# A change to a kernel

A Trainium2 kernel in Tile for eight cores. Each change is traced through the code before it is run; then its result is given, and at the end why.

## The inputs

From the reference program:

~~~python
kernel_name = 'mk_adaln_d2_jaxref_r8_e86b7f'
~~~

The reference program's inputs, by name, type and shape, before any split over the cores:

~~~text
L0_attn_x: bfloat16 [8, 1024, 128]
L0_attn_Wq: bfloat16 [512, 128]
L0_attn_Wk: bfloat16 [512, 128]
L0_attn_Wv: bfloat16 [1024, 128]
L0_ffn_w_q: bfloat16 [128, 2048]
L0_ffn_bn_gamma: bfloat16 [2048]
L0_ffn_bn_beta: bfloat16 [2048]
L0_ffn_keys: bfloat16 [8, 32, 2, 128]
L0_ffn_down_embed: bfloat16 [1024, 128]
L0_ffn_up_embed: bfloat16 [1024, 128]
L0_c: bfloat16 [8, 128]
L0_wmod: bfloat16 [128, 768]
L1_attn_W_qkva: bfloat16 [384, 128]
L1_attn_gamma: bfloat16 [128]
L1_ffn_W_r: bfloat16 [128, 128]
L1_ffn_W_k: bfloat16 [128, 128]
L1_ffn_W_v: bfloat16 [128, 128]
L1_ffn_mu_r: bfloat16 [128]
L1_ffn_mu_k: bfloat16 [128]
L1_c: bfloat16 [8, 128]
L1_wmod: bfloat16 [128, 768]
~~~

## The kernel

This version passes the check below.

~~~python
import concourse.bass as bass
import concourse.tile as tile
from concourse import mybir
from concourse.masks import make_identity
FT = mybir.ActivationFunctionType
OP = mybir.AluOpType
AX = mybir.AxisListType
ET = mybir.EngineType
f32 = mybir.dt.float32
bf16 = mybir.dt.bfloat16
f16 = mybir.dt.float16
i32 = mybir.dt.int32
PSUM = bass.MemoryType.PSUM
ALL = [list(range(8))]
LN_EXP = "natural_log_exp_and_others"
def input_shard_spec():
    core = ("core_a", "core_b", "hbm")
    return {
        "L0_attn_x": (core, None, None),
        "L0_c": (core, None),
        "L1_c": (core, None),
    }
def kernel(tc: tile.TileContext, ins: dict, outs: list) -> None:
    nc = tc.nc
    V, S, G, P = nc.vector, nc.scalar, nc.gpsimd, nc.tensor
    out = outs[0]
    with (
        tc.tile_pool(name="const", bufs=1) as cp,
        tc.tile_pool(name="work", bufs=2) as wp,
        tc.tile_pool(name="psA", bufs=2, space=PSUM) as psA,
        tc.tile_pool(name="psB", bufs=2, space=PSUM) as psB,
        tc.tile_pool(name="psC", bufs=2, space=PSUM) as psC,
    ):
        def T(shape, dt, name, tag=None):
            return cp.tile(shape, dt, name=name, tag=tag or name)
        def W(shape, dt, name, bufs=2):
            return wp.tile(shape, dt, name=name, bufs=bufs)
        def A(shape=(128, 1024), dt=f32):
            return psA.tile(list(shape), dt, name="pA")
        def B(shape=(128, 512), dt=f32):
            return psB.tile(list(shape), dt, name="pB")
        def C(shape=(128, 512), dt=f32):
            return psC.tile(list(shape), dt, name="pC")
        def load(name, shape, src, eng):
            t = T(shape, bf16, name)
            eng.dma_start(out=t[:], in_=src)
            return t
        def flat(ap):
            return ap.rearrange("p a b -> p (a b)")
        def mid(ap, shape):
            return ap.unsqueeze(1).to_broadcast(shape)
        sy, sc_, gp = nc.sync, nc.scalar, nc.gpsimd
        x = load("x", [128, 8, 128], ins["L0_attn_x"][0].rearrange("(c p u) d -> p c u d", p=128, u=2), sy)
        c0 = load("c0", [128, 1], ins["L0_c"].rearrange("a k -> k a"), sc_)
        wm0 = load("wm0", [128, 768], ins["L0_wmod"][:, :], sc_)
        wq = load("wq", [128, 4, 128], ins["L0_attn_Wq"].rearrange("(g p) d -> p g d", p=128), sy)
        wk = load("wk", [128, 4, 128], ins["L0_attn_Wk"].rearrange("(g p) d -> p g d", p=128), sy)
        wv = load("wv", [128, 8, 128], ins["L0_attn_Wv"].rearrange("(g p) d -> p g d", p=128), sc_)
        S.preload_act_table_set(LN_EXP)
        ident = T([128, 128], bf16, "ident")
        make_identity(nc, ident[:])
        fq = load("fq", [128, 2048], ins["L0_ffn_w_q"][:, :], sy)
        dn = load("dn", [128, 8, 128], ins["L0_ffn_down_embed"].rearrange("(c p) d -> p c d", p=128), sy)
        keys = load("keys", [32, 8, 2, 128], ins["L0_ffn_keys"].rearrange("h k s d -> k h s d"), sy)
        gam = load("gam", [128, 16], ins["L0_ffn_bn_gamma"].rearrange("(c p) -> p c", p=128), sy)
        bet = load("bet", [128, 16], ins["L0_ffn_bn_beta"].rearrange("(c p) -> p c", p=128), sy)
        iotx = T([128, 16, 32], i32, "iotx")
        G.iota(iotx[:], pattern=[[0, 16], [1, 32]], base=0, channel_multiplier=0)
        up = T([128, 32, 128], bf16, "up")
        for k in range(4):
            gp.dma_start(out=up[k * 32:(k + 1) * 32], in_=ins["L0_ffn_up_embed"].rearrange("(i j) d -> j i d", j=32))
        c1 = load("c1", [128, 1], ins["L1_c"].rearrange("a k -> k a"), sy)
        wm1 = load("wm1", [128, 768], ins["L1_wmod"][:, :], sy)
        wa = load("wa", [128, 3, 128], ins["L1_attn_W_qkva"].rearrange("(c p) d -> p c d", p=128), sy)
        gm1 = load("gm1", [128, 1], ins["L1_attn_gamma"].rearrange("(p a) -> p a", a=1), sy)
        wst = T([128, 3, 128], bf16, "wst")
        for k, n in enumerate(("L1_ffn_W_r", "L1_ffn_W_k", "L1_ffn_W_v")):
            sy.dma_start(out=wst[:, k, :], in_=ins[n][:, :])
        mur = load("mur", [128, 1], ins["L1_ffn_mu_r"].rearrange("(p a) -> p a", a=1), sy)
        muk = load("muk", [128, 1], ins["L1_ffn_mu_k"].rearrange("(p a) -> p a", a=1), sy)
        eps = T([128, 1], f32, "eps")
        V.memset(eps[:], 1e-5)
        one1 = T([128, 1], f32, "one1")
        V.memset(one1[:], 1.0)
        c43 = T([128, 1], f32, "c43")
        V.memset(c43[:], 43.0)
        def rsqrt(dst, v, n):
            y, a = W([128, n], f32, "rs_y"), W([128, n], f32, "rs_a")
            V.tensor_scalar(y[:].bitcast(i32), v.bitcast(i32), -0.5, float(0x5F3759DF), OP.mult, OP.add)
            for k in range(3):
                V.tensor_tensor(a[:], y[:], y[:], OP.mult)
                V.scalar_tensor_tensor(a[:], a[:], -0.5, v, OP.mult, OP.mult)
                V.scalar_tensor_tensor(dst if k == 2 else y[:], a[:], 1.5, y[:], OP.add, OP.mult)
        def ln_coef(src, t0, n):
            st, mv = W([128, n, 6], f32, "ln_st"), W([128, n, 2], f32, "ln_mv")
            rs, nb = W([128, n], f32, "ln_rs"), W([128, n], f32, "ln_nb")
            for t in range(n):
                V.bn_stats(st[:, t, :], src[:, t0 + t, :])
                V.bn_aggr(mv[:, t, :], st[:, t, :])
            S.activation(rs[:], mv[:, :, 1], FT.Ln, bias=eps[:])
            S.activation(rs[:], rs[:], FT.Exp, scale=-0.5)
            V.scalar_tensor_tensor(nb[:], mv[:, :, 0], -1.0, rs[:], OP.mult, OP.mult)
            return rs, nb
        def normalize(dst, src, t0, n, rs, nb, on_act):
            for t in range(n):
                if on_act(t):
                    S.activation(dst[:, t0 + t, :], src[:, t0 + t, :], FT.Identity, bias=nb[:, t:t + 1], scale=rs[:, t:t + 1])
                else:
                    V.tensor_scalar(dst[:, t0 + t, :], src[:, t0 + t, :], rs[:, t:t + 1], nb[:, t:t + 1], OP.mult, OP.add)
        def mod_columns(c, wm, name):
            cf, sg = W([128, 1], f32, "cf"), W([128, 1], f32, "sg")
            V.tensor_copy(cf[:], c[:])
            S.activation(sg[:], cf[:], FT.Exp, scale=-1.0)
            V.tensor_scalar(sg[:], sg[:], 1.0, None, OP.add)
            V.reciprocal(sg[:], sg[:])
            rep = T([128, 128], bf16, name + "r", "mrep")
            V.tensor_tensor(sg[:], sg[:], cf[:], OP.mult)
            V.tensor_copy(rep[:], sg[:].to_broadcast([128, 128]))
            pc, mc = B(), T([128, 6], f32, name + "c")
            for k in range(6):
                P.matmul(pc[:, k:k + 1], wm[:, k * 128:(k + 1) * 128], rep[:, 0:1], start=True, stop=True)
            V.tensor_copy(mc[:], pc[:, 0:6])
            V.tensor_scalar(mc[:, 1:5:3], mc[:, 1:5:3], 1.0, None, OP.add)
            clamp(mc[:, 2:6:3], 2)
            return rep, mc
        def clamp(g, n):
            lo, hi = W([128, 128], f32, "cl_lo"), W([128, 128], f32, "cl_hi")
            V.tensor_scalar(lo[:, :n], g, -0.25, None, OP.min)
            V.scalar_tensor_tensor(hi[:, :n], g, 0.25, lo[:, :n], OP.max, OP.subtract)
            V.scalar_tensor_tensor(hi[:, :n], g, 0.0, hi[:, :n], OP.is_ge, OP.mult)
            V.tensor_tensor(g, hi[:, :n], lo[:, :n], OP.add)
        def mod_rows(rep, wm, blocks, name):
            pb = B()
            for i, k in enumerate(blocks):
                P.matmul(pb[:, i * 128:(i + 1) * 128], rep[:], wm[:, k * 128:(k + 1) * 128], start=True, stop=True)
            n = len(blocks)
            mf, mb = T([128, n, 128], f32, name + "f", "mrowf"), T([128, n, 128], bf16, name + "b")
            V.tensor_copy(flat(mf[:]), pb[:, 0:n * 128])
            for i, k in enumerate(blocks):
                if k in (1, 4):
                    V.tensor_scalar(mf[:, i, :], mf[:, i, :], 1.0, None, OP.add)
                if k in (2, 5):
                    clamp(mf[:, i, :], 128)
            V.tensor_copy(flat(mb[:]), flat(mf[:]))
            return mb
        def fold(mc, k, name):
            L = T([128, 128], bf16, name)
            V.tensor_scalar(L[:], ident[:], mc[:, k:k + 1], None, OP.mult)
            V.tensor_scalar(L[0:1, :], L[0:1, :], mc[0:1, k:k + 1], None, OP.subtract)
            V.tensor_copy(L[:, 0:1], mc[:, k - 1:k])
            return L
        def vcopy(d, s):
            V.tensor_copy(d, s)
        def scopy(d, s):
            S.copy(d, s)
        def transpose4(pool, dst, src, t0, n, evac):
            pt = pool((128, 512), src.dtype)
            for t in range(n):
                P.transpose(pt[:, t * 128:(t + 1) * 128], src[:, t0 + t, :], ident[:])
            evac(flat(dst[:, t0:t0 + n, :]), pt[:, 0:n * 128])
        rep0, mc0 = mod_columns(c0, wm0, "m0")
        xh, h1T = T([128, 8, 128], bf16, "xh"), T([128, 8, 128], bf16, "h1T", "hs")
        wqT, wkT = T([128, 4, 128], bf16, "wqT", "rlu"), T([128, 4, 128], bf16, "wkT", "ka")
        transpose4(C, wqT, wq, 0, 4, scopy)
        transpose4(C, wkT, wk, 0, 4, scopy)
        for t0 in (0, 4):
            rs, nb = ln_coef(x, t0, 4)
            normalize(xh, x, t0, 4, rs, nb, lambda t: t % 2 == 1)
            transpose4(B, h1T, xh, t0, 4, lambda d, s: V.tensor_scalar(d, s, mc0[:, 1:2], mc0[:, 0:1], OP.mult, OP.add))
        V.memset(xh[:, :, 0:1], 1.0)
        h1f = flat(h1T[:])
        QT, KT = T([128, 4, 1024], bf16, "QT"), T([128, 4, 1024], bf16, "KT")
        def project(w, dst, g, q, evac, pool):
            pq = pool()
            P.matmul(pq[:], w[:, g, :], h1f[:, q * 512:(q + 1) * 512], start=True, stop=True)
            evac(dst[:, g, q * 512:(q + 1) * 512], pq[:])
        project(wkT, KT, 0, 0, vcopy, C)
        project(wqT, QT, 0, 0, scopy, C)
        project(wkT, KT, 0, 1, vcopy, C)
        La = fold(mc0, 1, "La")
        dga = T([128, 128], bf16, "dga")
        V.tensor_scalar(dga[:], ident[:], mc0[:, 2:3], None, OP.mult)
        tw = T([128, 8, 128], bf16, "tw", "xn")
        wvx = T([128, 8, 129], bf16, "wvx")
        V.memset(wvx[:, :, 128:129], 0.0)
        V.memset(wvx[0:1, :, 128:129], 1.0)
        def value_weights_a(h0):
            pw = B()
            for h in range(4):
                P.matmul(pw[:, h * 128:(h + 1) * 128], wv[:, h0 + h, :], dga[:], start=True, stop=True)
            V.tensor_copy(flat(tw[:, h0:h0 + 4, :]), pw[:])
        def value_weights_b(h0):
            pw = B()
            P.matmul(pw[:], La[:], flat(tw[:, h0:h0 + 4, :]), start=True, stop=True)
            V.tensor_copy(wvx[:, h0:h0 + 4, 0:128], pw[:].rearrange("p (a b) -> p a b", a=4))
        Lt = fold(mc0, 4, "Lt")
        fx, fxT = T([128, 2048], bf16, "fx"), T([128, 16, 128], bf16, "fxT")
        dnT, dnx = T([128, 8, 128], bf16, "dnT", "o1"), T([128, 1024], bf16, "dnx")
        kT = T([128, 16, 32], bf16, "kT")
        def prep_fx(k):
            pg = B()
            P.matmul(pg[:], Lt[:], fq[:, k * 512:(k + 1) * 512], start=True, stop=True)
            V.tensor_copy(fx[:, k * 512:(k + 1) * 512], pg[:])
        def prep_fxT(k0):
            pg = B()
            for k in range(4):
                P.matmul(pg[:, k * 128:(k + 1) * 128], fq[:, (k0 + k) * 128:(k0 + k + 1) * 128], Lt[:], start=True, stop=True)
            V.tensor_copy(flat(fxT[:, k0:k0 + 4, :]), pg[:])
        def prep_dnx(k):
            pg = B()
            P.matmul(pg[:], Lt[:], flat(dnT[:])[:, k * 512:(k + 1) * 512], start=True, stop=True)
            V.tensor_copy(dnx[:, k * 512:(k + 1) * 512], pg[:])
        def prep_kT(s):
            pk = B((128, 512), bf16)
            for h in range(8):
                P.transpose(pk[:, h * 32:(h + 1) * 32], keys[:, h, s, :], ident[0:32, 0:32])
            V.tensor_copy(kT[:, s * 8:(s + 1) * 8, :], pk[:, 0:256].rearrange("p (a b) -> p a b", a=8))
        late = {}
        def prep_up():
            mb = mod_rows(rep0, wm0, (5,), "m0")
            for k in range(4):
                V.tensor_tensor(up[:, k * 8:(k + 1) * 8, :], up[:, k * 8:(k + 1) * 8, :], mid(mb[:, 0, :], [128, 8, 128]), OP.mult)
        def prep_l1_cols():
            late["rep1"], late["mc1"] = mod_columns(c1, wm1, "m1")
        def prep_l1_rows():
            late["mb1"] = mod_rows(late["rep1"], wm1, (0, 1, 5), "m1")
        waT, wT = T([128, 3, 128], bf16, "waT"), T([128, 3, 128], bf16, "wT")
        wsc, wvg = T([128, 4, 128], bf16, "wsc"), T([128, 128], bf16, "wvg")
        def prep_wa():
            gs = T([128, 1], f32, "gs")
            V.tensor_scalar(gs[:], gm1[:], float(128 ** 0.5), None, OP.mult)
            transpose4(B, waT, wa, 0, 3, lambda d, s: V.tensor_scalar(d, s, gs[:], None, OP.mult))
        def prep_wT():
            transpose4(B, wT, wst, 0, 3, vcopy)
            mus = T([128, 4], f32, "mus")
            V.tensor_copy(mus[:, 0:1], mur[:])
            V.tensor_copy(mus[:, 2:3], muk[:])
            V.tensor_scalar(mus[:, 1:2], mur[:], -1.0, 1.0, OP.mult, OP.add)
            V.tensor_scalar(mus[:, 3:4], muk[:], -1.0, 1.0, OP.mult, OP.add)
            for k in range(4):
                V.tensor_scalar(wsc[:, k, :], wT[:, k // 2, :], mus[:, k:k + 1], None, OP.mult)
            V.tensor_tensor(wvg[:], wT[:, 2, :], late["mb1"][:, 2, :], OP.mult)
        iot = T([128, 32, 128], f16, "iot")
        def prep_iota(k):
            V.tensor_copy(iot[:, k * 8:(k + 1) * 8, :], iotx[:, 0, k * 8:(k + 1) * 8].unsqueeze(2).to_broadcast([128, 8, 128]))
        x2 = T([128, 8, 128], f32, "x2")
        xh2, xT = T([128, 8, 128], bf16, "xh2"), T([128, 8, 128], bf16, "xT")
        def ln2(t0, on_act):
            rs, nb = ln_coef(x2, t0, 4)
            normalize(xh2, x2, t0, 4, rs, nb, on_act)
            V.memset(xh2[:, t0:t0 + 4, 0:1], 1.0)
        def out_proj(ots, q, g, tp, r):
            py = B()
            y = py[:, 0:258].rearrange("p (a b) -> p a b", a=2)
            for k in range(2):
                t = tp * 2 + k
                P.matmul(y[:, k, :], ots[r][:, t * 128:(t + 1) * 128], wvx[:, 2 * g + r, :], start=True, stop=True)
            rl = W([128, 2], f32, "rl", 4)
            V.reciprocal(rl[:], y[:, :, 128])
            for k in range(2):
                t = q * 4 + tp * 2 + k
                base = x[:, t, :] if g == 0 and r == 0 else x2[:, t, :]
                V.scalar_tensor_tensor(x2[:, t, :], y[:, k, 0:128], rl[:, k:k + 1], base, OP.mult, OP.add)
        fill = [lambda: project(wkT, KT, 1, 0, vcopy, B), lambda: value_weights_a(0), lambda: value_weights_a(4),
                lambda: value_weights_b(0), lambda: project(wqT, QT, 1, 0, vcopy, B), lambda: project(wkT, KT, 1, 1, vcopy, B),
                lambda: value_weights_b(4),
                lambda: project(wkT, KT, 2, 0, vcopy, B), lambda: project(wqT, QT, 2, 0, vcopy, B), lambda: project(wkT, KT, 2, 1, vcopy, B),
                lambda: project(wkT, KT, 3, 0, vcopy, B), lambda: project(wqT, QT, 3, 0, vcopy, B), lambda: project(wkT, KT, 3, 1, vcopy, B)]
        fill += [lambda g=g: project(wqT, QT, g, 1, vcopy, B) for g in range(4)]
        fill += [lambda k=k: prep_fx(k) for k in range(4)] + [lambda k=k: prep_fxT(4 * k) for k in range(4)]
        fill += [lambda t=t: transpose4(B, dnT, dn, t, 4, vcopy) for t in (0, 4)] + [lambda k=k: prep_dnx(k) for k in range(2)]
        fill += [lambda s=s: prep_kT(s) for s in range(2)] + [prep_up, prep_l1_cols, prep_l1_rows, prep_wa, prep_wT]
        fill += [lambda k=k: prep_iota(k) for k in range(4)]
        units = [(q, g, kt) for q in range(2) for g in range(4) for kt in range(8)]
        scs = {}
        def scores(n):
            q, g, kt = units[n]
            sc = A()
            for r in range(2):
                P.matmul(sc[:, r * 512:(r + 1) * 512], KT[r * 64:(r + 1) * 64, g, kt * 128:(kt + 1) * 128],
                         QT[r * 64:(r + 1) * 64, g, q * 512:(q + 1) * 512], start=True, stop=True)
            scs[n] = sc
        proj = []
        with tc.manual_schedule(engines={ET.PE}):
            scores(0)
            scores(1)
            for n, (q, g, kt) in enumerate(units):
                if kt == 0:
                    acc = [C() for _ in range(2)]
                pe = W([128, 1024], bf16, "gt", 3)
                S.activation(pe[:], scs.pop(n)[:], FT.Exp)
                if n + 2 < len(units):
                    scores(n + 2)
                for r in range(2):
                    P.matmul(acc[r][:], xh[:, kt, :], pe[:, r * 512:(r + 1) * 512], start=kt == 0, stop=kt == 7)
                if kt % 2 == 1 and proj:
                    proj.pop(0)()
                elif fill:
                    fill.pop(0)()
                if kt == 7:
                    ot = W([128, 2, 512], bf16, "m")
                    ots = [ot[:, r, :] for r in range(2)]
                    for r in range(2):
                        (S.copy if n == 63 and r == 1 else V.tensor_copy)(ots[r], acc[r][:])
                    proj += [lambda ots=ots, q=q, g=g, tp=tp, r=r: out_proj(ots, q, g, tp, r) for tp in range(2) for r in range(2)]
                    if (q, g) == (0, 3):
                        proj.append(lambda: ln2(0, lambda t: False))
                        proj.append(lambda: transpose4(B, xT, xh2, 0, 4, vcopy))
            while fill:
                fill.pop(0)()
            while proj:
                proj.pop(0)()
        ln2(4, lambda t: t % 2 == 1)
        pC = C()
        for t in range(8):
            P.matmul(pC[:, 0:128], xh2[:, t, :], xh2[:, t, :], start=t == 0, stop=t == 7)
        Cs = T([128, 128], bf16, "Cs")
        V.tensor_scalar(Cs[:], pC[:, 0:128], 1.0 / 8192, None, OP.mult)
        transpose4(C, xT, xh2, 4, 4, scopy)
        mine = T([128, 32], f32, "mine")
        for k0 in range(0, 16, 4):
            pg = B()
            for k in range(4):
                P.matmul(pg[:, k * 128:(k + 1) * 128], fx[:, (k0 + k) * 128:(k0 + k + 1) * 128], Cs[:], start=True, stop=True)
            for k in range(4):
                j = W([128, 128], bf16, "junk")
                V.scalar_tensor_tensor(j[:], pg[:, k * 128:(k + 1) * 128], 1.0, fxT[:, k0 + k, :], OP.mult, OP.mult,
                                       accum_out=mine[:, 16 + k0 + k:17 + k0 + k])
            S.copy(mine[:, k0:k0 + 4], pg[:].rearrange("p (a b) -> p a b", a=4)[:, :, 0])
        every = T([128, 8, 32], f32, "every")
        with tc.collective(replica_groups=ALL, shared_outs=[every[:]], sems=1) as cc:
            (recv,) = cc.sems
            inc = cc.remote_dma_broadcast_einops(every[:], mine[:], remote_sem=recv, repeat="R p f -> S p R f")
            cc.wait_inc(recv, inc, acquire=[every[:]])
        xq = xT[:].rearrange("p t (q s) -> p q t s", q=4)
        ga = T([128, 8, 32, 32], bf16, "ga")
        def gelu(i0):
            pa = A()
            for i in range(4):
                for q in range(4):
                    P.matmul(pa[q * 32:(q + 1) * 32, i * 256:(i + 1) * 256], dnx[:, (i0 + i) * 32:(i0 + i + 1) * 32], xq[:, q],
                             start=True, stop=True, tile_position=(0, q * 32))
            S.activation(ga[:, :, i0:i0 + 4, :].rearrange("p t i s -> p i t s"), pa[:].rearrange("p (i t s) -> p i t s", i=4, t=8), FT.Gelu_apprx_tanh)
        for k in range(3):
            gelu(4 * k)
        tot = T([128, 32], f32, "tot")
        V.tensor_reduce(tot[:], every[:].rearrange("p r f -> p f r"), AX.X, OP.add)
        var = T([128, 16], f32, "var")
        V.tensor_tensor(var[:], tot[:, 0:16], tot[:, 0:16], OP.mult)
        V.tensor_tensor(var[:], tot[:, 16:32], var[:], OP.subtract)
        V.tensor_scalar(var[:], var[:], 0.0, 1e-5, OP.max, OP.add)
        sc16, bi16 = T([128, 16], f32, "sc16"), T([128, 16], f32, "bi16")
        rsqrt(sc16[:], var[:], 16)
        V.tensor_tensor(sc16[:], sc16[:], gam[:], OP.mult)
        k2 = T([128, 16, 32], bf16, "k2")
        V.tensor_tensor(k2[:], kT[:], sc16[:].unsqueeze(2).to_broadcast([128, 16, 32]), OP.mult)
        V.tensor_tensor(bi16[:], tot[:, 0:16], sc16[:], OP.mult)
        zb = T([128, 16, 128], bf16, "zb")
        G.memset(zb[:], 0.0)
        V.tensor_tensor(zb[:, :, 0], bet[:], bi16[:], OP.subtract)
        pwe = C()
        for k in range(16):
            P.matmul(pwe[:, k * 32:(k + 1) * 32], fxT[:, k, :], k2[:, k, :], start=True, stop=False)
            P.matmul(pwe[:, k * 32:(k + 1) * 32], zb[:, k, :], kT[:, k, :], start=False, stop=True)
        we = T([128, 512], bf16, "we")
        V.tensor_copy(we[:], pwe[:])
        x3 = T([128, 8, 128], f32, "x3")
        identh = T([128, 128], f16, "identh")
        V.tensor_copy(identh[:], ident[:])
        sel, RO = {}, {}
        def select(c):
            X8, Y8 = W([128, 16, 8], f32, "X8"), W([128, 16, 8], f32, "Y8")
            for u in range(2):
                psim = C()
                P.matmul(psim[:], xT[:, 2 * c + u, :], we[:], start=True, stop=True)
                sx = W([128, 16, 32], i32, "sx")
                V.scalar_tensor_tensor(sx[:], psim[:].bitcast(i32).rearrange("p (a b) -> p a b", a=16), -32, iotx[:], OP.bitwise_and, OP.bitwise_or)
                for h in range(8):
                    V.max(X8[:, u * 8 + h, :], sx[:, h, :].bitcast(f32))
                for h in range(8):
                    V.max(Y8[:, u * 8 + h, :], sx[:, 8 + h, :].bitcast(f32))
            xi, yi = W([128, 16, 8], i32, "xi"), W([128, 16, 8], i32, "yi")
            V.tensor_scalar(xi[:], X8[:].bitcast(i32), 31, 5, OP.bitwise_and, OP.logical_shift_left)
            V.tensor_scalar(yi[:], Y8[:].bitcast(i32), 31, None, OP.bitwise_and)
            cand, cidx = W([128, 16, 20], f32, "cand"), W([128, 16, 20], i32, "cidx")
            for E, o, a, b, op in ((V, cand, X8, Y8, OP.add), (V, cidx, xi, yi, OP.bitwise_or)):
                E.tensor_tensor(o[:, :, 0:8], a[:, :, 0:1].to_broadcast([128, 16, 8]), b[:], op)
                E.tensor_tensor(o[:, :, 8:12], a[:, :, 1:2].to_broadcast([128, 16, 4]), b[:, :, 0:4], op)
                E.tensor_tensor(o[:, :, 12:16].rearrange("p h (a b) -> p h a b", a=2), a[:, :, 2:4].unsqueeze(3).to_broadcast([128, 16, 2, 2]),
                                b[:, :, 0:2].unsqueeze(2).to_broadcast([128, 16, 2, 2]), op)
                E.tensor_tensor(o[:, :, 16:20], a[:, :, 4:8], b[:, :, 0:1].to_broadcast([128, 16, 4]), op)
            V.scalar_tensor_tensor(cand[:].bitcast(i32), cand[:].bitcast(i32), -1024, cidx[:], OP.bitwise_and, OP.bitwise_or)
            best = W([128, 16, 8], f32, "best")
            for h in range(16):
                V.max(best[:, h, :], cand[:, h, :])
            d8, z = W([128, 16, 8], f32, "d8"), W([128, 16], f32, "z")
            V.tensor_tensor(d8[:], best[:], best[:, :, 0:1].to_broadcast([128, 16, 8]), OP.subtract)
            S.activation(d8[:], d8[:], FT.Exp)
            V.tensor_reduce(z[:], d8[:], AX.X, OP.add)
            V.reciprocal(z[:], z[:])
            pack = W([128, 3, 128], f16, "pack")
            V.tensor_tensor(pack[:, 0, :].rearrange("p (h k) -> p h k", k=8), d8[:], z[:].unsqueeze(2).to_broadcast([128, 16, 8]), OP.mult)
            ib = W([128, 2, 128], i32, "ib")
            bi = flat(best[:]).bitcast(i32)
            V.tensor_scalar(ib[:, 0, :], bi, 5, 31, OP.logical_shift_right, OP.bitwise_and)
            V.tensor_scalar(ib[:, 1, :], bi, 31, None, OP.bitwise_and)
            V.tensor_copy(pack[:, 1:3, :], ib[:])
            ppk = C((128, 512), f16)
            for k in range(3):
                P.transpose(ppk[:, k * 128:(k + 1) * 128], pack[:, k, :], identh[:])
            pkT = W([128, 3, 128], f16, "pkT")
            S.copy(flat(pkT[:]), ppk[:, 0:384])
            sel[c] = pkT
        def build(c):
            pkT = sel.pop(c)
            O = T([128, 32, 128], f16, "O%d" % c, ("QT", "KT")[c % 2])
            sh = [128, 32, 128]
            V.tensor_tensor(O[:], iot[:], mid(pkT[:, 1, :], sh), OP.is_equal)
            R2 = W([128, 32, 128], f16, "R2", 2)
            for k in range(0, 32, 8):
                R = W([128, 8, 128], f16, "R")
                V.tensor_tensor(R[:], iot[:, k:k + 8, :], mid(pkT[:, 2, :], [128, 8, 128]), OP.is_equal)
                V.tensor_tensor(R2[:, k:k + 8, :], R[:], mid(pkT[:, 0, :], [128, 8, 128]), OP.mult)
            RO[c] = (R2, O)
        def tokens(c):
            R, O = RO.pop(c)
            pgs = [A((128, 32, 32)) for _ in range(2)]
            for s_ in range(32):
                for q in range(4):
                    for u in range(2):
                        tk = q * 32 + s_
                        P.matmul(pgs[u][q * 32:(q + 1) * 32, s_, :], R[u * 64:(u + 1) * 64, :, tk], O[u * 64:(u + 1) * 64, :, tk],
                                 start=True, stop=True, tile_position=(u * 64, q * 32))
            return pgs
        def mix(c, pgs):
            py = B()
            for u in range(2):
                t = 2 * c + u
                gt, m = W([128, 32, 32], bf16, "gt", 3), W([128, 32, 32], bf16, "m")
                S.copy(gt[:], pgs[u][:].rearrange("p s i -> p i s"))
                V.tensor_tensor(m[:], gt[:], ga[:, t], OP.mult)
                for i in range(32):
                    for q in range(4):
                        P.matmul(py[q * 32:(q + 1) * 32, u * 128:(u + 1) * 128], m[q * 32:(q + 1) * 32, i, :], up[q * 32:(q + 1) * 32, i, :],
                                 start=i == 0, stop=i == 31, tile_position=(q * 32, q * 32))
            V.tensor_tensor(flat(x3[:, 2 * c:2 * c + 2, :]), py[:, 0:256], flat(x2[:, 2 * c:2 * c + 2, :]), OP.add)
        mc1, mb1 = late["mc1"], late["mb1"]
        x4 = T([128, 8, 128], f32, "x4", "fq")
        xh4, xnT = T([128, 8, 128], bf16, "xh4", "xh2b"), T([128, 4, 128, 2], bf16, "xnT")
        ys, o1 = T([128, 4, 256], f32, "ys", "fx"), T([128, 4, 128, 2], bf16, "o1")
        hs = T([128, 1025], bf16, "hs")
        V.memset(hs[:, 0:1], 0.0)
        ob = T([128, 8, 128], bf16, "ob", "xh")
        def sigmoid(dst, src, n):
            e = W([128, n], f32, "sg_e")
            S.activation(e[:], src, FT.Relu, bias=c43[:])
            S.activation(e[:], e[:], FT.Exp, scale=-1.0, bias=c43[:])
            S.activation(e[:], e[:], FT.Ln, bias=one1[:])
            S.activation(dst, e[:], FT.Exp, scale=-1.0)
        def layer1(c):
            t0 = 2 * c
            rs, nb = ln_coef(x3, t0, 2)
            xh3, h3 = W([128, 2, 128], f16, "xh3"), W([128, 2, 128], f16, "h3")
            for t in range(2):
                S.activation(xh3[:, t, :], x3[:, t0 + t, :], FT.Identity, bias=nb[:, t:t + 1], scale=rs[:, t:t + 1])
            V.tensor_tensor(h3[:], xh3[:], mid(mb1[:, 1, :], [128, 2, 128]), OP.mult)
            V.tensor_tensor(h3[:], h3[:], mid(mb1[:, 0, :], [128, 2, 128]), OP.add)
            nn, sq = W([128, 2], f32, "nn"), W([128, 2, 128], f16, "sq")
            for t in range(2):
                S.activation(sq[:, t, :], h3[:, t, :], FT.Square, accum_out=nn[:, t:t + 1])
            V.tensor_scalar(nn[:], nn[:], 1e-24, None, OP.max)
            S.activation(nn[:], nn[:], FT.Ln)
            S.activation(nn[:], nn[:], FT.Exp, scale=-0.5)
            xn = W([128, 2, 128], bf16, "xnb")
            for t in range(2):
                V.tensor_scalar(xn[:, t, :], h3[:, t, :], nn[:, t:t + 1], None, OP.mult)
            pt = B((128, 512), bf16)
            for t in range(2):
                P.transpose(pt[:, t * 128:(t + 1) * 128], xn[:, t, :], ident[:])
            S.copy(xnT[:, c].rearrange("p a u -> p u a"), pt[:, 0:256].rearrange("p (u a) -> p u a", u=2))
            xc = flat(xnT[:, c])
            pa, pq = B(), C()
            P.matmul(pa[:, 0:256], waT[:, 2, :], xc, start=True, stop=True)
            P.matmul(pa[:, 256:512], waT[:, 1, :], xc, start=True, stop=True)
            P.matmul(pq[:, 0:256], waT[:, 0, :], xc, start=True, stop=True)
            sa = W([128, 256], f32, "sa")
            sigmoid(sa[:], pa[:, 0:256], 256)
            V.tensor_tensor_scan(ys[:, c, :], sa[:], pa[:, 256:512], 0.0 if c == 0 else ys[:, c - 1, 255:256], OP.mult, OP.add)
            V.scalar_tensor_tensor(flat(o1[:, c]), pq[:, 0:256], mc1[:, 2:3], ys[:, c, :], OP.mult, OP.mult)
            pt = B((128, 512), bf16)
            for t in range(2):
                P.transpose(pt[:, t * 128:(t + 1) * 128], o1[:, c, :, t], ident[:])
            V.tensor_tensor(flat(x4[:, t0:t0 + 2, :]), pt[:, 0:256], flat(x3[:, t0:t0 + 2, :]), OP.add)
            rs, nb = ln_coef(x4, t0, 2)
            for t in range(2):
                S.activation(xh4[:, t0 + t, :], x4[:, t0 + t, :], FT.Identity, bias=nb[:, t:t + 1], scale=rs[:, t:t + 1])
            pt = B((128, 512), bf16)
            for t in range(2):
                P.transpose(pt[:, t * 128:(t + 1) * 128], xh4[:, t0 + t, :], ident[:])
            o = 1 + c * 256
            S.activation(hs[:, o:o + 256].rearrange("p (a u) -> p u a", u=2), pt[:, 0:256].rearrange("p (u a) -> p u a", u=2), FT.Identity,
                         bias=mc1[:, 3:4], scale=mc1[:, 4:5])
            now, prev = hs[:, o:o + 256], hs[:, o - 1:o + 255]
            pk, prv = C(), B()
            P.matmul(pk[:, 0:256], wsc[:, 2, :], now, start=True, stop=False)
            P.matmul(pk[:, 0:256], wsc[:, 3, :], prev, start=False, stop=True)
            rl, ka = W([128, 256], bf16, "relu"), W([128, 128, 2], bf16, "ka2")
            S.activation(rl[:], pk[:, 0:256], FT.Relu)
            V.tensor_tensor(flat(ka[:]), rl[:], rl[:], OP.mult)
            for t in range(2):
                P.matmul(prv[:, t * 128:(t + 1) * 128], now.rearrange("p (a u) -> p a u", u=2)[:, :, t], wsc[:, 0, :], start=True, stop=False)
                P.matmul(prv[:, t * 128:(t + 1) * 128], prev.rearrange("p (a u) -> p a u", u=2)[:, :, t], wsc[:, 1, :], start=False, stop=True)
                P.matmul(prv[:, 256 + t * 128:384 + t * 128], ka[:, :, t], wvg[:], start=True, stop=True)
            sr = W([128, 256], f32, "sr")
            sigmoid(sr[:], prv[:, 0:256], 256)
            V.tensor_tensor(sr[:], prv[:, 256:512], sr[:], OP.mult)
            oc = flat(ob[:, t0:t0 + 2, :])
            V.tensor_tensor(oc, sr[:], flat(x4[:, t0:t0 + 2, :]), OP.add)
            allo = T([128, 8, 256], bf16, "allo%d" % c, ("fxT", "zb", "keys", "allo3")[c])
            with tc.collective(replica_groups=ALL, shared_outs=[allo[:]], sems=1) as cc:
                (rcv,) = cc.sems
                inc = cc.remote_dma_broadcast_einops(allo[:], oc, remote_sem=rcv, repeat="R p f -> S p R f")
                cc.wait_inc(rcv, inc, acquire=[allo[:]])
            dst = out.rearrange("r (c p u) d -> c p r (u d)", p=128, u=2)[c]
            sy.dma_start(out=dst[:, 0:4], in_=allo[:, 0:4, :])
            sc_.dma_start(out=dst[:, 4:8], in_=allo[:, 4:8, :])
        select(0)
        build(0)
        for k in range(3, 8):
            gelu(4 * k)
        S.preload_act_table_set(LN_EXP)
        for c in range(4):
            pgs = tokens(c)
            if c < 3:
                select(c + 1)
            mix(c, pgs)
            if c < 3:
                build(c + 1)
            layer1(c)
~~~

## The check

Each version is built for the chip and then run in the instruction-level simulator with its race detector on. The run must end, and the outputs must be finite and agree with the reference within bounds. A version can fail by a data race, a semaphore race, a deadlock, NaN or inf, wrong values, a read of memory that it has not written, or a refusal by the build. The simulator fills memory that was never written with NaN and refuses most reads of bytes that still belong to an earlier tile. Tile gives a tile its slot at its first write; tiles of one tag take their slots in the order in which the code first writes them, while other ready work may be reordered; a deadlock over slots is found when the kernel is built. The race detector takes semaphore waits and drains, with what follows from them, as order. Queue order serves between TensorE's matmuls and transposes, except in the row-tile case below; on another engine it does not order a compute instruction's write after an earlier compute instruction's read, whatever the distance. It also counts as data races, when nothing orders them, two engines on one PSUM bank and 32-partition quadrant, reads included; two matmuls from different row tiles of one tiling mode into one bank and quadrant; and two Pool instructions in which different Q7 cores both read or both write the same 16 partitions, the cores being counted from each operand's start partition. A wait on an engine's compute instruction covers its earlier compute instructions. Most reads of SBUF or PSUM bytes last written under another tensor's name are refused, padding included.

## Change 1, to the kernel above

~~~diff
--- before.py
+++ after.py
@@ -91,14 +91,19 @@
                 V.tensor_tensor(a[:], y[:], y[:], OP.mult)
                 V.scalar_tensor_tensor(a[:], a[:], -0.5, v, OP.mult, OP.mult)
                 V.scalar_tensor_tensor(dst if k == 2 else y[:], a[:], 1.5, y[:], OP.add, OP.mult)
-        def ln_coef(src, t0, n):
+        def ln_coef(src, t0, n, on_act=True):
             st, mv = W([128, n, 6], f32, "ln_st"), W([128, n, 2], f32, "ln_mv")
             rs, nb = W([128, n], f32, "ln_rs"), W([128, n], f32, "ln_nb")
             for t in range(n):
                 V.bn_stats(st[:, t, :], src[:, t0 + t, :])
                 V.bn_aggr(mv[:, t, :], st[:, t, :])
-            S.activation(rs[:], mv[:, :, 1], FT.Ln, bias=eps[:])
-            S.activation(rs[:], rs[:], FT.Exp, scale=-0.5)
+            if on_act:
+                S.activation(rs[:], mv[:, :, 1], FT.Ln, bias=eps[:])
+                S.activation(rs[:], rs[:], FT.Exp, scale=-0.5)
+            else:
+                ve = W([128, n], f32, "ln_ve")
+                V.tensor_scalar(ve[:], mv[:, :, 1], 1e-5, None, OP.add)
+                rsqrt(rs[:], ve[:], n)
             V.scalar_tensor_tensor(nb[:], mv[:, :, 0], -1.0, rs[:], OP.mult, OP.mult)
             return rs, nb
         def normalize(dst, src, t0, n, rs, nb, on_act):
@@ -158,6 +163,15 @@
             for t in range(n):
                 P.transpose(pt[:, t * 128:(t + 1) * 128], src[:, t0 + t, :], ident[:])
             evac(flat(dst[:, t0:t0 + n, :]), pt[:, 0:n * 128])
+        def two(dst, terms, n):
+            pa, pb = B(), B()
+            for o, l, m in terms:
+                w = m.shape[-1]
+                for p, k in ((pa, slice(0, 64)), (pb, slice(64, 128))):
+                    P.matmul(p[:, o:o + w], l[k], m[k], start=True, stop=True)
+            sb = W([128, 512], f32, "two")
+            V.tensor_copy(sb[:, 0:n], pa[:, 0:n])
+            V.tensor_tensor(dst, sb[:, 0:n], pb[:, 0:n], OP.add)
         rep0, mc0 = mod_columns(c0, wm0, "m0")
         xh, h1T = T([128, 8, 128], bf16, "xh"), T([128, 8, 128], bf16, "h1T", "hs")
         wqT, wkT = T([128, 4, 128], bf16, "wqT", "rlu"), T([128, 4, 128], bf16, "wkT", "ka")
@@ -184,32 +198,22 @@
         wvx = T([128, 8, 129], bf16, "wvx")
         V.memset(wvx[:, :, 128:129], 0.0)
         V.memset(wvx[0:1, :, 128:129], 1.0)
+        def project2(w, dst, g, q):
+            two(dst[:, g, q * 512:(q + 1) * 512], [(0, w[:, g, :], h1f[:, q * 512:(q + 1) * 512])], 512)
         def value_weights_a(h0):
-            pw = B()
-            for h in range(4):
-                P.matmul(pw[:, h * 128:(h + 1) * 128], wv[:, h0 + h, :], dga[:], start=True, stop=True)
-            V.tensor_copy(flat(tw[:, h0:h0 + 4, :]), pw[:])
+            two(flat(tw[:, h0:h0 + 4, :]), [(h * 128, wv[:, h0 + h, :], dga[:]) for h in range(4)], 512)
         def value_weights_b(h0):
-            pw = B()
-            P.matmul(pw[:], La[:], flat(tw[:, h0:h0 + 4, :]), start=True, stop=True)
-            V.tensor_copy(wvx[:, h0:h0 + 4, 0:128], pw[:].rearrange("p (a b) -> p a b", a=4))
+            two(wvx[:, h0:h0 + 4, 0:128], [(0, La[:], flat(tw[:, h0:h0 + 4, :]))], 512)
         Lt = fold(mc0, 4, "Lt")
         fx, fxT = T([128, 2048], bf16, "fx"), T([128, 16, 128], bf16, "fxT")
         dnT, dnx = T([128, 8, 128], bf16, "dnT", "o1"), T([128, 1024], bf16, "dnx")
         kT = T([128, 16, 32], bf16, "kT")
         def prep_fx(k):
-            pg = B()
-            P.matmul(pg[:], Lt[:], fq[:, k * 512:(k + 1) * 512], start=True, stop=True)
-            V.tensor_copy(fx[:, k * 512:(k + 1) * 512], pg[:])
+            two(fx[:, k * 512:(k + 1) * 512], [(0, Lt[:], fq[:, k * 512:(k + 1) * 512])], 512)
         def prep_fxT(k0):
-            pg = B()
-            for k in range(4):
-                P.matmul(pg[:, k * 128:(k + 1) * 128], fq[:, (k0 + k) * 128:(k0 + k + 1) * 128], Lt[:], start=True, stop=True)
-            V.tensor_copy(flat(fxT[:, k0:k0 + 4, :]), pg[:])
+            two(flat(fxT[:, k0:k0 + 4, :]), [(k * 128, fq[:, (k0 + k) * 128:(k0 + k + 1) * 128], Lt[:]) for k in range(4)], 512)
         def prep_dnx(k):
-            pg = B()
-            P.matmul(pg[:], Lt[:], flat(dnT[:])[:, k * 512:(k + 1) * 512], start=True, stop=True)
-            V.tensor_copy(dnx[:, k * 512:(k + 1) * 512], pg[:])
+            two(dnx[:, k * 512:(k + 1) * 512], [(0, Lt[:], flat(dnT[:])[:, k * 512:(k + 1) * 512])], 512)
         def prep_kT(s):
             pk = B((128, 512), bf16)
             for h in range(8):
@@ -245,78 +249,88 @@
             V.tensor_copy(iot[:, k * 8:(k + 1) * 8, :], iotx[:, 0, k * 8:(k + 1) * 8].unsqueeze(2).to_broadcast([128, 8, 128]))
         x2 = T([128, 8, 128], f32, "x2")
         xh2, xT = T([128, 8, 128], bf16, "xh2"), T([128, 8, 128], bf16, "xT")
-        def ln2(t0, on_act):
-            rs, nb = ln_coef(x2, t0, 4)
-            normalize(xh2, x2, t0, 4, rs, nb, on_act)
-            V.memset(xh2[:, t0:t0 + 4, 0:1], 1.0)
-        def out_proj(ots, q, g, tp, r):
+        def ln2(c, last):
+            rs, nb = ln_coef(x2, 2 * c, 2, last)
+            normalize(xh2, x2, 2 * c, 2, rs, nb, lambda t: last and t == 1)
+            V.memset(xh2[:, 2 * c:2 * c + 2, 0:1], 1.0)
+        def out_proj(ot, c, g, r):
             py = B()
-            y = py[:, 0:258].rearrange("p (a b) -> p a b", a=2)
             for k in range(2):
-                t = tp * 2 + k
-                P.matmul(y[:, k, :], ots[r][:, t * 128:(t + 1) * 128], wvx[:, 2 * g + r, :], start=True, stop=True)
+                P.matmul(py[:, k * 129:k * 129 + 129], ot[:, r, k * 128:(k + 1) * 128], wvx[:, 2 * g + r, :], start=True, stop=True)
             rl = W([128, 2], f32, "rl", 4)
-            V.reciprocal(rl[:], y[:, :, 128])
+            V.reciprocal(rl[:], py[:, 128:258:129])
             for k in range(2):
-                t = q * 4 + tp * 2 + k
+                t = 2 * c + k
                 base = x[:, t, :] if g == 0 and r == 0 else x2[:, t, :]
-                V.scalar_tensor_tensor(x2[:, t, :], y[:, k, 0:128], rl[:, k:k + 1], base, OP.mult, OP.add)
-        fill = [lambda: project(wkT, KT, 1, 0, vcopy, B), lambda: value_weights_a(0), lambda: value_weights_a(4),
-                lambda: value_weights_b(0), lambda: project(wqT, QT, 1, 0, vcopy, B), lambda: project(wkT, KT, 1, 1, vcopy, B),
-                lambda: value_weights_b(4),
-                lambda: project(wkT, KT, 2, 0, vcopy, B), lambda: project(wqT, QT, 2, 0, vcopy, B), lambda: project(wkT, KT, 2, 1, vcopy, B),
-                lambda: project(wkT, KT, 3, 0, vcopy, B), lambda: project(wqT, QT, 3, 0, vcopy, B), lambda: project(wkT, KT, 3, 1, vcopy, B)]
-        fill += [lambda g=g: project(wqT, QT, g, 1, vcopy, B) for g in range(4)]
+                V.scalar_tensor_tensor(x2[:, t, :], py[:, k * 129:k * 129 + 128], rl[:, k:k + 1], base, OP.mult, OP.add)
+        fill = [lambda: project2(wkT, KT, 1, 0), lambda: project2(wqT, QT, 1, 0), lambda: project2(wkT, KT, 1, 1),
+                lambda: value_weights_a(0), lambda: value_weights_b(0), lambda: value_weights_a(4), lambda: value_weights_b(4)]
+        fill += [lambda g=g, w=w, d=d, q=q: project2(w, d, g, q) for g in (2, 3) for w, d, q in ((wkT, KT, 0), (wqT, QT, 0), (wkT, KT, 1))]
+        fill += [lambda g=g: project2(wqT, QT, g, 1) for g in range(4)]
+        fill += [lambda k=k: prep_dnx(k) for k in range(2)]
         fill += [lambda k=k: prep_fx(k) for k in range(4)] + [lambda k=k: prep_fxT(4 * k) for k in range(4)]
-        fill += [lambda t=t: transpose4(B, dnT, dn, t, 4, vcopy) for t in (0, 4)] + [lambda k=k: prep_dnx(k) for k in range(2)]
-        fill += [lambda s=s: prep_kT(s) for s in range(2)] + [prep_up, prep_l1_cols, prep_l1_rows, prep_wa, prep_wT]
-        fill += [lambda k=k: prep_iota(k) for k in range(4)]
-        units = [(q, g, kt) for q in range(2) for g in range(4) for kt in range(8)]
+        units = [(c, g, j) for c in range(4) for g in range(4) for j in range(4)]
         scs = {}
         def scores(n):
-            q, g, kt = units[n]
-            sc = A()
-            for r in range(2):
-                P.matmul(sc[:, r * 512:(r + 1) * 512], KT[r * 64:(r + 1) * 64, g, kt * 128:(kt + 1) * 128],
-                         QT[r * 64:(r + 1) * 64, g, q * 512:(q + 1) * 512], start=True, stop=True)
+            c, g, j = units[n]
+            sc = A((128, 2, 2, 256))
+            for k in range(2):
+                for r in range(2):
+                    h, o = slice(r * 64, r * 64 + 64), (2 * j + k) * 128
+                    P.matmul(sc[:, r, k, :], KT[h, g, o:o + 128], QT[h, g, c * 256:(c + 1) * 256], start=True, stop=True)
             scs[n] = sc
         proj = []
         with tc.manual_schedule(engines={ET.PE}):
+            for t in (0, 4):
+                transpose4(B, dnT, dn, t, 4, scopy)
+            for k in range(2):
+                prep_kT(k)
             scores(0)
             scores(1)
-            for n, (q, g, kt) in enumerate(units):
-                if kt == 0:
+            for n, (c, g, j) in enumerate(units):
+                if j == 0:
                     acc = [C() for _ in range(2)]
-                pe = W([128, 1024], bf16, "gt", 3)
-                S.activation(pe[:], scs.pop(n)[:], FT.Exp)
+                pe = W([128, 2, 2, 256], bf16, "gt", 3)
+                S.activation(pe[:].rearrange("p a b c -> p (a b c)"), scs.pop(n)[:].rearrange("p a b c -> p (a b c)"), FT.Exp)
                 if n + 2 < len(units):
                     scores(n + 2)
-                for r in range(2):
-                    P.matmul(acc[r][:], xh[:, kt, :], pe[:, r * 512:(r + 1) * 512], start=kt == 0, stop=kt == 7)
-                if kt % 2 == 1 and proj:
-                    proj.pop(0)()
+                if j == 1:
+                    while proj:
+                        proj.pop(0)()
                 elif fill:
                     fill.pop(0)()
-                if kt == 7:
-                    ot = W([128, 2, 512], bf16, "m")
-                    ots = [ot[:, r, :] for r in range(2)]
-                    for r in range(2):
-                        (S.copy if n == 63 and r == 1 else V.tensor_copy)(ots[r], acc[r][:])
-                    proj += [lambda ots=ots, q=q, g=g, tp=tp, r=r: out_proj(ots, q, g, tp, r) for tp in range(2) for r in range(2)]
-                    if (q, g) == (0, 3):
-                        proj.append(lambda: ln2(0, lambda t: False))
-                        proj.append(lambda: transpose4(B, xT, xh2, 0, 4, vcopy))
+                for k in range(2):
+                    for h in range(2):
+                        hs_ = slice(h * 64, h * 64 + 64)
+                        P.matmul(acc[h][:].rearrange("p (a b) -> p a b", a=2), xh[hs_, 2 * j + k, :], pe[hs_, :, k, :],
+                                 start=j == 0 and k == 0, stop=j == 3 and k == 1)
+                if j == 3:
+                    ot, o0 = W([128, 2, 256], bf16, "m"), W([128, 512], f32, "two")
+                    V.tensor_copy(o0[:], acc[0][:])
+                    V.tensor_tensor(flat(ot[:]), o0[:], acc[1][:], OP.add)
+                    proj += [lambda ot=ot, c=c, g=g, r=r: out_proj(ot, c, g, r) for r in range(2)]
+                    if g == 3 and c < 3:
+                        proj.append(lambda c=c: ln2(c, False))
+                    if g == 0 and c > 0:
+                        proj.append(lambda c=c: transpose4(B, xT, xh2, 2 * c - 2, 2, vcopy))
             while fill:
                 fill.pop(0)()
             while proj:
                 proj.pop(0)()
-        ln2(4, lambda t: t % 2 == 1)
+            prep_up()
+            prep_l1_cols()
+            prep_l1_rows()
+            prep_wa()
+            prep_wT()
+            for k in range(4):
+                prep_iota(k)
+        ln2(3, True)
         pC = C()
         for t in range(8):
             P.matmul(pC[:, 0:128], xh2[:, t, :], xh2[:, t, :], start=t == 0, stop=t == 7)
         Cs = T([128, 128], bf16, "Cs")
         V.tensor_scalar(Cs[:], pC[:, 0:128], 1.0 / 8192, None, OP.mult)
-        transpose4(C, xT, xh2, 4, 4, scopy)
+        transpose4(C, xT, xh2, 6, 2, scopy)
         mine = T([128, 32], f32, "mine")
         for k0 in range(0, 16, 4):
             pg = B()
@@ -340,9 +354,9 @@
                 for q in range(4):
                     P.matmul(pa[q * 32:(q + 1) * 32, i * 256:(i + 1) * 256], dnx[:, (i0 + i) * 32:(i0 + i + 1) * 32], xq[:, q],
                              start=True, stop=True, tile_position=(0, q * 32))
-            S.activation(ga[:, :, i0:i0 + 4, :].rearrange("p t i s -> p i t s"), pa[:].rearrange("p (i t s) -> p i t s", i=4, t=8), FT.Gelu_apprx_tanh)
-        for k in range(3):
-            gelu(4 * k)
+            return S.activation(ga[:, :, i0:i0 + 4, :].rearrange("p t i s -> p i t s"), pa[:].rearrange("p (i t s) -> p i t s", i=4, t=8), FT.Gelu_apprx_tanh)
+        for k in range(8):
+            last = gelu(4 * k)
         tot = T([128, 32], f32, "tot")
         V.tensor_reduce(tot[:], every[:].rearrange("p r f -> p f r"), AX.X, OP.add)
         var = T([128, 16], f32, "var")
@@ -395,7 +409,13 @@
                 V.max(best[:, h, :], cand[:, h, :])
             d8, z = W([128, 16, 8], f32, "d8"), W([128, 16], f32, "z")
             V.tensor_tensor(d8[:], best[:], best[:, :, 0:1].to_broadcast([128, 16, 8]), OP.subtract)
-            S.activation(d8[:], d8[:], FT.Exp)
+            if c == 0:
+                with tc.issue_after(last.ins):
+                    pre = S.preload_act_table_set(LN_EXP)
+                with tc.issue_after(pre.ins):
+                    S.activation(d8[:], d8[:], FT.Exp)
+            else:
+                S.activation(d8[:], d8[:], FT.Exp)
             V.tensor_reduce(z[:], d8[:], AX.X, OP.add)
             V.reciprocal(z[:], z[:])
             pack = W([128, 3, 128], f16, "pack")
@@ -526,9 +546,6 @@
             sc_.dma_start(out=dst[:, 4:8], in_=allo[:, 4:8, :])
         select(0)
         build(0)
-        for k in range(3, 8):
-            gelu(4 * k)
-        S.preload_act_table_set(LN_EXP)
         for c in range(4):
             pgs = tokens(c)
             if c < 3:
~~~

### Trace

1. The diff, hunk by hunk.
 - `ln_coef` gains a DVE branch using `ln_ve` and `rsqrt`.
 - `two` is new: two `B()` tiles, row tiles 0:64 and 64:128, and an f32 work tile with tag `two` of [128,512].
 - `project2`, `value_weights_a/b`, `prep_fx`, `prep_fxT` and `prep_dnx` now go through `two`.
 - `ln2` and `out_proj` work per chunk `c` of two tiles; `fill` is reordered; `units` become (c, g, j), 4×4×4.
 - `scores` writes a [128,2,2,256] tile of `psA`; the accumulators split K over row tiles; `ot` sums the two halves.
 - The preparations of dnT and kT move ahead of the loop; the other preparations move behind it.
 - All eight `gelu` calls precede `tot`; the table preload moves into `select(0)`.

2. `ln_coef` with `on_act=False`. `ve` is written by `V.tensor_scalar(ve[:], mv[:, :, 1], 1e-5, None, OP.add)` before `rsqrt` reads it. `dst` is written at k == 2, before `nb` reads `rs`. Tags `rs_y` and `rs_a` are shared with the later n=16 call, and slots are sized to the largest tile. No fault there.

3. `two`: do the row tiles meet in one bank? Each `B()` tile is 512 f32, so one 2 KiB bank. `pa` takes only rows 0:64 and `pb` only rows 64:128. `pa` and `pb` are live together, so their banks differ. With two slots, the next `two` reuses them only after the DVE reads. The Trainium skill's PSUM page warns about different row tiles in one bank and quadrant; here each tile has one. `V.tensor_tensor(dst, sb[:, 0:n], pb[:, 0:n], OP.add)` has one PSUM input, and the same page allows at most one. This closes.

4. `two` with a 3-D destination. `value_weights_b` passes `wvx[:, h0:h0 + 4, 0:128]`, shape [128,4,128], against inputs of [128,512]. The removed line rearranged `pw` to match. Element counts agree at 512 per partition and the order is the same. Whether the builder demands equal shapes is not in the printed lines, so this stays an open risk of refusal and not a finding.

5. `scores` banks. The tile is 1024 f32, so two banks; index r selects 512 columns and so the bank. Row tile r writes only bank r, with k choosing the 256-column half. The flags `start=True, stop=True` clear bits only, and nothing accumulates there. This closes.

6. The accumulators. `acc[h]` receives only row tile h, eight matmuls per group: j=0,k=0 starts, j=3,k=1 stops. The summed halves are `o0` (copy of `acc[0]`) plus `acc[1]`, which equals the contraction over 128 keys. `ot` is [128,2,256] and r selects its half, matching `pe[hs_, :, k, :]`. Values agree with the old form.

7. The operands of `scores(n + 2)` must have been written before it in the code. Before the loop only three projections exist: `project(wkT, KT, 0, 0, vcopy, C)`, `project(wqT, QT, 0, 0, scopy, C)` and `project(wkT, KT, 0, 1, vcopy, C)`. They cover group 0 alone. Everything for group 1 is in `fill`, whose first entries are KT(1,0), QT(1,0), KT(1,1).

8. First trips by hand.
 - n=0, unit (0,0,0): `scores(2)` is issued, then j is 0, so `elif fill` pops KT(1,0).
 - n=1, unit (0,0,1): `scores(3)` is issued. `if j == 1:` is true, so `while proj` runs over an empty list, and the `elif` is skipped. Nothing is popped.
 - n=2, unit (0,0,2): `scores(4)` is issued first. `units[4]` is (0,1,0), so g=1. It reads `KT[h, 1, 0:256]` and `QT[h, 1, 0:256]`. Only afterwards does `fill.pop(0)()` run `project2(wqT, QT, 1, 0)`.

9. Question: does some other line write QT group 1 before that matmul? `T([128, 4, 1024], bf16, "QT")` makes one tile; its sole writers are the projections, and only columns 0:512 of group 0 are written by then. The later `O` tiles that share the tag come after the loop. Could Tile place the late projection first? It tracks dependencies in traced order, so a read traced before a write becomes a write-after-read, and PE is in code order under `tc.manual_schedule(engines={ET.PE})`. The matmul of `scores(4)` therefore reads `QT[:, 1, 0:256]` while no instruction has written it. Nothing closes this.

10. Is it a single slip? At n=5, unit (0,1,1), `while proj` runs `out_proj` for g=0, which reads `wvx[:, 0, :]`. The pops so far are KT(1,0) at n=0, QT(1,0) at n=2, KT(1,1) at n=3, `value_weights_a(0)` at n=4. `value_weights_b(0)` comes at n=6. So columns 0:128 of `wvx` are unwritten there too; only column 128 was set by memset. At n=6, `scores(8)` wants KT group 2, entry 7 of `fill`, while five entries at most have gone.

11. A middle trip: n=17, unit (1,0,1), pops `out_proj` for c=0, g=3 and then `ln2(0, False)`; the transpose for tiles 0 and 1 is appended at n=19 and run at n=21, after `ln2(0)`. The last trip n=63 leaves two `out_proj` calls for the closing `while proj`, before `ln2(3, True)`. These orders hold.

12. The `fill` lambdas bind by default arguments, so no late binding arises. `rl` takes `py[:, 128:258:129]`, columns 128 and 257, which are the two denominator columns.

13. `gelu` earlier: `dnx` and `xT` are complete by then, and `ga` is written whole before `mix`. `last` is the final activation, and the preload then the first Exp follow it on ScalarE through `tc.issue_after`. No fault shows.

14. Weighing. The read of QT group 1 at `scores(4)` is certain on every schedule, since the write is traced later and its matmuls stand later in the same PE order; the reads of `wvx` and KT group 2 repeat it. The bytes have never been written, so NaN may follow, but the unwritten read comes first. A refusal over the 3-D destination is possible only. The forecast is a read of unwritten memory.

Verdict before the run: it reads memory that it has not written, or goes out of bounds (chance of passing: 3 in 100).

### Result

The version read memory that it had not written, or went out of bounds.

~~~text
concourse.bass_interp.WorkerFailure: Worker process crashed during simulation: 1 (exit code 1), 2 (exit code 1), 3 (exit code 1), 4 (exit code 1), 5 (exit code 1), 6 (exit code 1), 7 (exit code 1), 8 (exit code 1)
Worker 1 raised RuntimeError: Attempt to read data for sbuf tensor QT_258 (id: 48) accessed memory that's uninitialized
(The other workers' errors are in this exception's `raised`, and on stderr.)
~~~

## Trying a fix

Steps 8 and 9 found it: tensor `QT_258` is `QT`, read by `scores(4)` before its group 1 exists. Step 10's reads share the shortage. The repair tried here puts five more `fill` entries ahead of the loop, leaving each later deadline met by the existing pops.

~~~diff
--- before.py
+++ after.py
@@ -288,4 +288,6 @@
             scores(0)
             scores(1)
+            for _ in range(5):
+                fill.pop(0)()
             for n, (c, g, j) in enumerate(units):
                 if j == 0:
~~~

KT(1,0), QT(1,0), KT(1,1) and `value_weights_b(0)` precede the loop. Entries 8 and 9 then go by n=4, before `scores(8)`; entry 10 goes at n=6, entry 12 at n=8, entry 13 at n=10, before `scores(10)`, `scores(12)` and `scores(14)`. No tile is added. The 3-D destination in `value_weights_b` has not yet been executed in the simulator, and a later fault could still be hidden, so some doubt remains. Chance of passing: 80 in 100.

The patched version passed the check.

The run confirms that five early pops are enough in the simulator; the patched version was not run on a chip. The patch cures the fault, because every producer is now issued before its reader. It gives up interleaving those five preparations with the loop's trips, while the split into row tiles and chunks stays.

## Why change 1 failed

The deciding rule is in the check's text, that memory not yet written may as a rule not be read; the order comes from the code. The former kernel was protected by eight trips per group: QT(1,0) went at n=4 and `scores(8)` came at n=6.

A chip would be harmed too: the scores would be formed from leftover SBUF bytes, since the code puts the write after the read.

The trace in hindsight. The forecast was right, by the right cause. Steps 8 and 9 decided it.

Step 1 is false in "the other preparations move behind it": `prep_dnx`, `prep_fx` and `prep_fxT` stay in `fill`; the forecast does not rest on it.

Step 6 is false in "equals the contraction over 128 keys": `acc[0]` and `acc[1]` each accumulate 64 keys from each of eight key tiles, so their sum covers 1024 keys. Its conclusion that the values agree stands.

Step 12 is false in "The `fill` lambdas bind by default arguments": the first seven have no defaults and pass literals; its conclusion stands.

Step 4's doubt is settled: the build accepted the 3-D destination with 2-D inputs, and the patched version ran with it.

Step 10's later faults hold on recount, though the failing run stopped before either. The patched version has neither: `value_weights_b(0)` is the last of the five early pops, and KT(2,0) goes at n=3, ahead of `scores(8)` at n=6.

To carry over. When a change alters the trips per group, the order of the queue or the trips that pop it, in a software-pipelined loop that feeds its producers from a queue, list for each read of a queued result, lookahead or not, the trip that issues it and the trip that pops its producer, counting trips that pop nothing. Within one trip, compare the order of the lines too.
